# A change to a kernel

A Trainium2 kernel in raw Bass. Each change is traced through the code before it is run; then its result is given, and at the end why.

## The inputs

From the reference program:

~~~python
kernel_name = 'mk_seq_postln_d2_jaxref_r8_5086c0'
~~~

The reference program's inputs, by name, type and shape:

~~~text
L0_attn_x: float32 [16, 256, 128]
L0_attn_log_A: float32 [128, 32]
L0_attn_B_w: float32 [32, 128]
L0_attn_B_b: float32 [32]
L0_attn_C_w: float32 [32, 128]
L0_attn_C_b: float32 [32]
L0_attn_D_skip: float32 [128]
L0_attn_dt_w: float32 [128, 128]
L0_attn_dt_b: float32 [128]
L0_ffn_w_freq_real: float32 [128, 128]
L0_ffn_w_freq_imag: float32 [128, 128]
L0_ffn_bias: float32 [128]
L1_attn_xk: float32 [4, 128, 128]
L1_attn_xv: float32 [4, 128, 128]
L1_attn_time_decay: float32 [128, 1]
L1_attn_time_first: float32 [128, 1]
L1_attn_time_mix_k: float32 [1, 1, 128]
L1_attn_time_mix_v: float32 [1, 1, 128]
L1_attn_time_mix_r: float32 [1, 1, 128]
L1_attn_Wk: float32 [128, 128]
L1_attn_Wv: float32 [128, 128]
L1_attn_Wr: float32 [128, 128]
L1_attn_Wo: float32 [128, 128]
L1_ffn_w_gate: float32 [352, 128]
L1_ffn_w_up: float32 [352, 128]
L1_ffn_w_down: float32 [128, 352]
~~~

## The kernel

This version passes the check below. Parts that the changes do not touch are left out, as marked.

~~~python
from contextlib import ExitStack
import numpy as np
import concourse.bass as bass
from concourse import mybir
F32 = mybir.dt.float32
BF16 = mybir.dt.bfloat16
I32 = mybir.dt.int32
ALU = mybir.AluOpType
ACT = mybir.ActivationFunctionType
AX = mybir.AxisListType
P = 128
BATCH, SEQ = 16, 256
ROWS = BATCH * SEQ
CH = 512
NCH = ROWS // CH
SPC = CH // SEQ
TPC = CH // P
NST = 32
DL = P // NST
NG = P // DL
QD = 4
FF = 352
FT = 88
NFT = FF // FT
FCH = [(0, 128), (128, 128), (256, 96)]
QB = 16
PAD = SEQ + 1
CREDIT = 2
LN_EPS = 1e-5
K_CLAMP, K_EPS = 60.0, 1e-8
EXP_MASK = 0x7F800000
HALF_DOWN = 1.0 - 2.0 ** -24
MAGIC = 1.5 * 2.0 ** 22
(V_DTB, V_BB, V_CB, V_D1, V_DECAY, V_FIRST, V_MK, V_MV, V_MR, V_LOGA) = range(10)
NV = 9 + NG
(W_DT, W_FR, W_FI, W_COS, W_SIN, W_NSIN, W_COSN, W_NSINN, W_ID, W_K, W_V, W_R, W_O) = range(13)
NW = 13
WQN = 2 * NFT * P + FF
NB = 4
NH = 8
HB = 4
NU = 3
G_NORM2, G_NORM1 = 12, 14
LAG = 6
VP_A, VP_W, VP_Z = 5, 23, 33
def ready(c):
    return c + (1 + CREDIT)
def free(c):
    return c + (CREDIT - 1)
def build(nc, xT, vecs, mats, bcw, bias, wq_in, sel_in, red_in, out):
    with ExitStack() as ctx:
        def sb(name, shape, dt=F32):
            return ctx.enter_context(nc.sbuf_tensor(name, shape, dt))
        def sem(name):
            return ctx.enter_context(nc.semaphore(name))
# ... lines 56 to 62 left out
        mat = sb("mat", [P, NW, P])
# ... lines 64 to 73 left out
        wq = sb("wq", [P, WQN])[:, :]
        late = sb("late", [P, 2 * FF + 3 * P])
        wgT, wuT = late[:, 0:FF], late[:, FF:2 * FF]
        wdT = late[:, 2 * FF:].rearrange("p (j d) -> p j d", d=P)
# ... lines 78 to 85 left out
        ARENA = 26 * CH
        arena = sb("arena", [P, ARENA])
        top = [0]
        def work(n):
            a = arena[:, top[0]:top[0] + n]
            top[0] += n
            assert top[0] <= ARENA, top[0]
            return a
# ... lines 94 to 100 left out
        parts = [[part3[i // 3][k][:, i % 3, :] for k in range(2)] for i in range(6)]
# ... lines 102 to 104 left out
        top[0] = 0
        av = [work(CH) for _ in range(NB)]
        ub = [work(CH) for _ in range(NB)]
        hh = [work(CH) for _ in range(NH)]
        pp = [work(CH) for _ in range(NH)]
        sT = work(CH)
        xr2 = work(CH)
        top[0] = 0
        kc = [work(SPC * PAD) for _ in range(2)]
        kv = [work(SPC * PAD) for _ in range(2)]
        kve = [work(CH) for _ in range(2)]
        vc = [work(CH) for _ in range(2)]
        skv = work(SPC * PAD); sk = work(SPC * PAD)
        wkv = work(CH); wk = work(CH); rec = work(CH)
        th = [work(CH) for _ in range(2)]
        o1 = work(CH)
        oT = work(CH)
        top[0] = 0
        x3 = [work(CH) for _ in range(2)]
        xn = work(CH); xp = work(CH); xs = work(CH); xq = work(CH)
        xam = work(CH // QB); xsc = work(CH // QB); xri = work(CH // QB)
        xqT = [work(CH) for _ in range(2)]
        hth = [work(FF) for _ in range(HB)]
        hv = [work(FF) for _ in range(HB)]
        hn = [work(FF) for _ in range(HB)]
        hp = [work(FF) for _ in range(HB)]
        hs = [work(FF) for _ in range(HB)]
        ham = [work(FF // QB) for _ in range(HB)]
        hsc = [work(FF // QB) for _ in range(HB)]
        hri = [work(FF // QB) for _ in range(HB)]
        hqT = [work(3 * P) for _ in range(2)]
        UBANK = (2, 3, 4)
        WBANK = (4, 5, 7)
        bank = [ctx.enter_context(nc.psum_tensor(f"bank{i}", [P, CH], F32)) for i in range(8)]
        s_vec = sem("vec_loaded"); s_mat = sem("mats_loaded"); s_x = sem("x_loaded")
        s_wq = sem("ffn_weights_loaded"); s_sel = sem("selectors_loaded")
        s_out = sem("out_stored")
        s_vprep = sem("vector_prep")
        s_aprep = sem("scalar_prep")
        s_gprep = sem("gpsimd_prep")
        s_pprep = sem("tensor_prep")
        a_mm = sem("a_products")
        a_abs = sem("a_softplus")
        a_ln = sem("a_log")
        a_bc = sem("a_bc_out")
        a_rl = sem("a_relu")
        a_dt = sem("a_dt")
        a_u = sem("a_u")
        a_hi = sem("a_split_scalar")
        a_rd = sem("a_rest_dt")
        a_ru = sem("a_rest_u")
        a_mv = [sem(f"a_parts_moved{k}") for k in range(2)]
        a_sp = sem("a_parts_spread")
        b_dt = sem("b_dt_spread"); b_u = sem("b_u_spread")
        b_a = sem("b_decay"); b_ub = sem("b_drive")
        b_h = sem("b_state"); b_p = sem("b_read"); b_red = sem("b_reduced")
        b_yT = sem("b_y_out"); b_tr = sem("b_rows_ready"); b_rows = sem("b_rows_out")
        chunk_sems = {}
        def csem(name):
            chunk_sems[name] = sem(name)
            return chunk_sems[name]
        n_st = [sem(f"norm{i}_partial") for i in range(4)]
        n_mv = [csem(f"norm{i}_moments") for i in range(4)]
        n_ve = [csem(f"norm{i}_var_eps") for i in range(4)]
        n_rs = [csem(f"norm{i}_rstd") for i in range(4)]
        n_x = [csem(f"norm{i}_applied") for i in range(4)]
        f_tr = csem("x1_transposed"); f_ev = csem("x1_transposed_out"); f_mm = csem("fourier_product")
# ... lines 172 to 181 left out
        def az(c):
            return rows[:, bass.ds(c * TPC, TPC), :]
        def az_flat(c):
            return az(c).rearrange("p t d -> p (t d)")
        block = ctx.enter_context(nc.Block())
        spill = nc.dram_tensor("part_spill", (P, 2, 3, ROWS), BF16, kind="Internal").ap()
        @block.sync
        def _(sp):
# ... lines 190 to 192 left out
            sp.dma_start(bcm[:, :, :], bcw).then_inc(s_mat, 16)
            sp.dma_start(mat[:, :, :], mats).then_inc(s_mat, 16)
            sp.dma_start(xt[:, :], xT).then_inc(s_x, 16)
            sp.dma_start(wq, wq_in).then_inc(s_wq, 16)
            sp.dma_start(rows[0:96, 0:8, :], sel_in).then_inc(s_sel, 16)
            sp.dma_start(red[:, :], red_in).then_inc(s_sel, 16)
# ... lines 199 to 224 left out
        def _(pool):
# ... lines 226 to 232 left out
            def split_u(c, k):
                x = xt[:, bass.ds(c * CH, CH)]
                pool.wait_ge(a_dt, ready(c))
                pool.nop(nofuse=True)
                nc.gpsimd.tensor_tensor(uu[k], dtt[k], x, ALU.mult).then_inc(a_u, 1)
                pool.wait_ge(a_hi, 4 * c + 2)
                pool.wait_ge(a_u, c + 1)
                nc.gpsimd.tensor_tensor(ru[k], uu[k], parts[3][k], ALU.subtract).then_inc(a_ru, 1)
                pool.wait_ge(a_hi, 4 * c + 4)
                pool.wait_ge(a_ru, 2 * c + 1 + 2 * CREDIT)
                nc.gpsimd.tensor_tensor(parts[5][k], ru[k], parts[4][k], ALU.subtract).then_inc(a_ru, 1)
            pool.wait_ge(s_x, 16)
            with pool.Fori(0, NCH - 1, 2) as c:
                for k in range(2):
                    pool.wait_ge(a_mv[k], c * 16 + 16)
# ... lines 248 to 251 left out
            def read(c, g):
                pool.wait_ge(b_h, c * NG + (g + 1 + NH))
                pool.wait_ge(b_red, c * NG + (g + 1))
                pool.nop(nofuse=True)
                nc.gpsimd.tensor_tensor(pp[g % NH], hh[g % NH], crep[:, bass.ds(c * CH, CH)],
                                        ALU.mult).then_inc(b_p, 1)
            def rsqrt(i, c):
                pool.wait_ge(n_ve[i], ready(c))
                nc.gpsimd.tensor_tensor(rstd[:, i, :], ves[:, i, :], nhalf[:, :], ALU.pow).then_inc(n_rs[i], 1)
            def chunk(c, before=True, before2=True):
                for g in range(NG):
                    read(c, g)
                    if g == G_NORM2 + 1 and before2:
                        rsqrt(1, c - 2)
                    if g == G_NORM1 + 1 and before:
                        rsqrt(0, c - 1)
            chunk(0, False, False)
            chunk(1, True, False)
            with pool.Fori(2, NCH) as c:
                chunk(c)
            rsqrt(1, NCH - 2)
            rsqrt(0, NCH - 1)
            rsqrt(1, NCH - 1)
            def seqs(a):
                return a.rearrange("p (s t) -> p s t", s=SPC)
            def key_value(c, k):
                pool.wait_ge(r_kc, ready(c))
                pool.wait_ge(r_vc, ready(c))
                pool.wait_ge(r_skv, free(c))
                pool.wait_ge(r_kve, free(c))
                nc.gpsimd.tensor_tensor(seqs(kv[k])[:, :, 1:PAD], seqs(vc[k]), seqs(kc[k])[:, :, 1:PAD],
                                        ALU.mult).then_inc(r_kv, 1)
            def rwkv(c, k, last=False):
                pool.wait_ge(r_kve, ready(c))
                pool.wait_ge(r_skv, ready(c))
                pool.wait_ge(r_o1, c + CREDIT)
                nc.gpsimd.tensor_tensor(seqs(wkv), seqs(kve[k]), seqs(skv)[:, :, 0:SEQ], ALU.add).then_inc(r_wkv, 1)
                if not last:
                    key_value(c + 1, 1 - k)
                pool.wait_ge(r_rc, ready(c))
                pool.wait_ge(r_o1, ready(c))
                pool.wait_ge(r_mm, c + CREDIT)
                nc.gpsimd.tensor_tensor(oT, o1, rec, ALU.mult).then_inc(r_oT, 1)
            key_value(0, 0)
            rwkv(0, 0)
            with pool.Fori(1, NCH - 2, 2) as c:
                for k in range(2):
                    rsqrt(2, c + k - 1)
                    rwkv(c + k, 1 - k)
            rsqrt(2, NCH - 2)
            rwkv(NCH - 1, 1, last=True)
            rsqrt(2, NCH - 1)
            def blocks(a):
                return a.rearrange("p (b e) -> p b e", e=QB)
            def spread(s):
                return s.unsqueeze(2).to_broadcast([P, s.shape[1], QB])
            def norm_x(c, k):
                pool.wait_ge(x_am, ready(c))
                pool.wait_ge(x_s, c + CREDIT)
                nc.gpsimd.tensor_tensor(blocks(xn), blocks(x3[k]), spread(xri), ALU.mult).then_inc(x_n, 1)
            def quant_x(c):
                pool.wait_ge(x_s, ready(c))
                nc.gpsimd.tensor_tensor(xs, xs, xp, ALU.subtract).then_inc(x_qs, 1)
                pool.wait_ge(x_qs, ready(c))
                pool.wait_ge(x_tr, c + CREDIT)
                nc.gpsimd.tensor_tensor(blocks(xq), blocks(xs), spread(xsc), ALU.mult).then_inc(x_q, 1)
            def norm_h(c, t):
                pool.wait_ge(h_am, c * (3 * TPC) + (3 * t + 3))
                pool.wait_ge(h_s, c * TPC + (t + 1))
                nc.gpsimd.tensor_tensor(blocks(hn[t]), blocks(hv[t]), spread(hri[t]),
                                        ALU.mult).then_inc(h_n, 1)
            def quant_h(c, t):
                pool.wait_ge(h_s, c * TPC + (t + 1 + HB))
                nc.gpsimd.tensor_tensor(hs[t], hs[t], hp[t], ALU.subtract).then_inc(h_qs, 1)
                pool.wait_ge(h_qs, c * TPC + (t + 1))
                nc.gpsimd.tensor_tensor(blocks(hs[t]), blocks(hs[t]), spread(hsc[t]),
                                        ALU.mult).then_inc(h_q, 1)
# ... lines 329 to 351 left out
        def _(act):
            act.wait_ge(s_vec, 16)
            nc.scalar.activation(cst[:, 2:3], vec[:, V_DECAY:V_DECAY + 1], ACT.Exp).then_inc(s_aprep, 1)
            nc.scalar.activation(cst[:, 3:4], vec[:, V_FIRST:V_FIRST + 1], ACT.Exp).then_inc(s_aprep, 1)
            nc.scalar.activation(asc[:, :], vec[:, V_LOGA:V_LOGA + NG], ACT.Exp).then_inc(s_aprep, 1)
            act.wait_ge(s_aprep, 1)
            nc.scalar.activation(cst[:, 4:5], cst[:, 2:3], ACT.Exp, scale=-1.0).then_inc(s_aprep, 1)
            for s in (b_a, b_yT, f_ev, g_ev, g_row, r_vc, r_kc, r_kve, r_th, x_ld, x_ev):
                act.sem_inc(s, CREDIT)
            act.sem_inc(a_bc, 4)
            act.sem_inc(h_ev, 4)
            act.wait_ge(s_pprep, 1)
            nc.scalar.activation(pq[:, :, :], bank[6][:, 0:2 * P].rearrange("p (a b) -> p a b", b=P),
                                 ACT.Copy).then_inc(s_aprep, 1)
            act.wait_ge(s_pprep, 2)
            nc.scalar.activation(mfft[:, :], bank[7][:, 0:P], ACT.Copy).then_inc(s_aprep, 1)
            def bc_out(c, k):
                cols = bass.ds(c * CH, CH)
                act.wait_ge(a_mm, c * 3 + 3)
                nc.scalar.activation(brep[:, cols], bank[2 + k][:, :], ACT.Identity,
                                     bias=vec[:, V_BB:V_BB + 1]).then_inc(a_bc, 1)
                nc.scalar.activation(crep[:, cols], bank[4 + k][:, :], ACT.Identity,
                                     bias=vec[:, V_CB:V_CB + 1]).then_inc(a_bc, 1)
            def softplus(c, k):
                act.wait_ge(a_mm, c * 3 + 1)
                if k == 0:
                    act.wait_ge(s_gprep, 2)
                act.nop(nofuse=True)
                nc.scalar.activation(az(c), bank[k][:, :], ACT.Abs, bias=vec[:, V_DTB:V_DTB + 1]).then_inc(a_abs, 1)
                act.wait_ge(a_abs, 2 * c + 1)
                act.nop(nofuse=True)
                nc.scalar.activation(az(c), az(c), ACT.Exp, scale=-1.0).then_inc(a_abs, 1)
            def split(c, k):
                act.wait_ge(a_dt, ready(c))
                nc.scalar.activation(parts[0][k], dtt[k], ACT.Copy).then_inc(a_hi, 1)
                act.wait_ge(a_u, c + 1)
                nc.scalar.activation(parts[3][k], uu[k], ACT.Copy).then_inc(a_hi, 1)
                act.wait_ge(a_rd, 2 * c + 1)
                nc.scalar.activation(parts[1][k], rdt[k], ACT.Copy).then_inc(a_hi, 1)
                act.wait_ge(a_ru, 2 * c + 1 + 2 * CREDIT)
                nc.scalar.activation(parts[4][k], ru[k], ACT.Copy).then_inc(a_hi, 1)
            with act.Fori(0, NCH - 1, 2) as c:
                for k in range(2):
# ... lines 395 to 402 left out
            with act.Fori(0, NCH - 1, 2) as c:
                for k in range(2):
                    act.wait_ge(a_mv[k], c * 16 + 16)
                    split(c + k, k)
            act.wait_ge(s_vprep, VP_W)
            for k in range(2):
                act.wait_ge(a_mv[k], NCH * 16 + 16)
            def decay(c, g):
                act.wait_ge(b_dt, c * NG + (g + 1))
                act.wait_ge(b_h, c * NG + (g + 1 + NH - NB))
                nc.scalar.activation(
                    av[g % NB].rearrange("p (s t) -> p s t", s=SPC)[:, :, 1:SEQ],
                    bank[g % 2][:, :].rearrange("p (s t) -> p s t", s=SPC)[:, :, 1:SEQ],
                    ACT.Exp, scale=asc[:, g:g + 1]).then_inc(b_a, 1)
            def y_out(c):
                act.wait_ge(b_red, c * NG + (NG + NH))
                act.wait_ge(b_tr, c + CREDIT)
                nc.scalar.activation(sT, bank[5][:, :], ACT.Copy).then_inc(b_yT, 1)
            def x1_out(c):
                act.wait_ge(f_tr, ready(c))
                act.wait_ge(f_mm, c + CREDIT)
                nc.scalar.activation(xT1, bank[6][:, :], ACT.Copy).then_inc(f_ev, 1)
            def x2_rows(c):
                act.wait_ge(n_x[1], ready(c))
                act.nop(nofuse=True)
                nc.scalar.activation(rows[:, bass.ds(c * TPC, TPC), :],
                                     xr2.rearrange("p (t d) -> p t d", d=P), ACT.Copy).then_inc(g_row, 1)
            def x2_out(c):
                act.wait_ge(g_tr, ready(c))
                act.nop(nofuse=True)
                nc.scalar.activation(xt[:, bass.ds(c * CH, CH)], bank[7][:, :], ACT.Copy).then_inc(g_ev, 1)
            def scan_chunk(c, before=True, before2=True):
                for g in range(NG):
                    decay(c, g)
                    if g == 1 and before2:
                        x1_out(c - 2)
                    if g == 4 and before:
                        y_out(c - 1)
                    if g == 28 and before2:
                        x2_rows(c - 2)
                    if g == 31 and before2:
                        x2_out(c - 2)
            scan_chunk(0, False, False)
            scan_chunk(1, True, False)
            with act.Fori(2, NCH) as c:
                scan_chunk(c)
            x1_out(NCH - 2)
            y_out(NCH - 1)
            x2_rows(NCH - 2)
            x2_out(NCH - 2)
            x1_out(NCH - 1)
            x2_rows(NCH - 1)
            x2_out(NCH - 1)
            act.wait_ge(s_pprep, 3)
            nc.scalar.activation(wgT, bank[WBANK[0]][:, 0:FF], ACT.Copy).then_inc(s_aprep, 1)
            nc.scalar.activation(wuT, bank[WBANK[1]][:, 0:FF], ACT.Copy, scale=0.5).then_inc(s_aprep, 1)
            for j, (_, n) in enumerate(FCH):
                nc.scalar.activation(wdT[0:n, j, :], bank[WBANK[2]][0:n, j * P:(j + 1) * P],
                                     ACT.Copy).then_inc(s_aprep, 1)
            def seqs(a):
                return a.rearrange("p (s t) -> p s t", s=SPC)
            def keys(c, k):
                act.wait_ge(r_min, ready(c))
                nc.scalar.activation(seqs(kc[k])[:, :, 1:PAD], seqs(kc[k])[:, :, 1:PAD],
                                     ACT.Exp).then_inc(r_kc, 1)
                act.wait_ge(r_vr, ready(c))
                act.wait_ge(r_kv, free(c))
                nc.scalar.activation(vc[k], bank[1 + 3 * k][:, :], ACT.Copy).then_inc(r_vc, 1)
                act.wait_ge(r_o1, free(c))
                nc.scalar.activation(th[k], bank[2 + 3 * k][:, :], ACT.Tanh, scale=0.5).then_inc(r_th, 1)
                act.wait_ge(r_kv, ready(c))
                act.wait_ge(r_wkv, free(c))
                nc.scalar.activation(seqs(kve[k]), seqs(kv[k])[:, :, 1:PAD], ACT.Copy,
                                     scale=cst[:, 3:4]).then_inc(r_kve, 1)
            act.wait_ge(n_rs[1], ready(NCH - 1))
            with act.Fori(0, NCH - 1, 2) as c:
                for k in range(2):
                    keys(c + k, k)
            def x_evac(c, k):
                act.wait_ge(x_tr, ready(c))
                if not isinstance(c, int) or c > 1:
                    act.wait_ge(h_gu, c * TPC - TPC)
                nc.scalar.activation(xqT[k], bank[0][:, :], ACT.Copy).then_inc(x_ev, 1)
            def load_x(c, k):
                act.wait_ge(n_x[2], ready(c))
                act.wait_ge(x_n, free(c))
                act.nop(nofuse=True)
                nc.scalar.activation(x3[k].rearrange("p (t d) -> p t d", d=P), rows[:, bass.ds(c * TPC, TPC), :],
                                     ACT.Copy).then_inc(x_ld, 1)
            def tanh_g(c, t):
                act.wait_ge(h_gu, c * TPC + (t + 1))
                act.wait_ge(h_t, c * TPC + (t + 1))
                nc.scalar.activation(hth[t], bank[1 + t % 2][:, 0:FF], ACT.Tanh, scale=0.5).then_inc(h_th, 1)
            def h_evac(c, t):
                act.wait_ge(h_tr, c * TPC + (t + 1 + HB))
                act.wait_ge(h_dn, c * TPC + (t + 1))
                nc.scalar.activation(hqT[t % 2][:, 0:2 * P], bank[5][:, 0:2 * P], ACT.Copy).then_inc(h_ev, 1)
                nc.scalar.activation(hqT[t % 2][0:96, 2 * P:3 * P], bank[5][0:96, 2 * P:3 * P],
                                     ACT.Copy).then_inc(h_ev, 1)
            def ffn(c, k, cur=True, prev=True, following=True):
                for t in range(TPC):
# ... lines 504 to 526 left out
        def _(dve):
# ... lines 528 to 534 left out
            def step(ins):
                prep[0] += 1
                ins.then_inc(s_vprep, 1)
            nc.vector.memset(onesr[:, :], 1.0).then_inc(s_vprep, 1)
            prep[0] = 1
            dve.wait_ge(s_vec, 16)
            dve.wait_ge(s_aprep, 4)
            step(nc.vector.tensor_scalar(asc[:, :], asc[:, :], -1.0, None, ALU.mult))
            step(nc.vector.tensor_scalar(cst[:, 8:11], vec[:, V_MK:V_MR + 1], -1.0, 1.0, ALU.mult, ALU.add))
            step(nc.vector.tensor_scalar(cst[:, 11:12], vec[:, V_D1:V_D1 + 1], 1.0, None, ALU.add))
            dve.wait_ge(s_vprep, prep[0])
            dve.wait_ge(s_mat, 32)
            step(nc.vector.tensor_scalar(diag[:, :], mat[:, W_ID, :], cst[:, 11:12], None, ALU.mult))
# ... lines 548 to 554 left out
            step(nc.vector.memset(qz[:, :, :], 0.0))
            dve.wait_ge(s_vprep, prep[0])
            step(nc.vector.tensor_scalar(qz[:, :, 1:PAD], qz[:, :, 1:PAD], cst[:, 4:5], None, ALU.add))
            def relu(c):
                return relu_all[:, bass.ds(c * CH, CH)]
            def positive(c, k):
                dve.wait_ge(a_abs, 2 * c + 1)
                nc.vector.tensor_scalar(relu(c), bank[k][:, :], vec[:, V_DTB:V_DTB + 1], 0.0,
                                        ALU.add, ALU.max).then_inc(a_rl, 1)
            def softplus(c, k):
                dve.wait_ge(a_ru, 2 * c + 2)
                dve.wait_ge(a_ln, c + 1)
                dve.wait_ge(a_rl, ready(c))
                nc.vector.tensor_tensor(dtt[k], relu(c), az_flat(c), ALU.add).then_inc(a_dt, 1)
            def split(c, k):
                dve.wait_ge(a_hi, 4 * c + 1)
                dve.wait_ge(a_dt, ready(c))
                nc.vector.tensor_tensor(rdt[k], dtt[k], parts[0][k], ALU.subtract).then_inc(a_rd, 1)
                dve.wait_ge(a_hi, 4 * c + 3)
                dve.wait_ge(a_rd, 2 * c + 1)
                nc.vector.tensor_tensor(parts[2][k], rdt[k], parts[1][k], ALU.subtract).then_inc(a_rd, 1)
            with dve.Fori(0, NCH - 1, 2) as c:
                for k in range(2):
# ... lines 578 to 583 left out
            def blocks(a):
                return a.rearrange("p (b e) -> p b e", e=QB)
            def spread(s):
                return s.unsqueeze(2).to_broadcast([P, s.shape[1], QB])
            dve.wait_ge(s_wq, 16)
            def after(ins):
                step(ins)
                dve.wait_ge(s_vprep, prep[0])
            after(nc.vector.tensor_reduce(wam, blocks(wq), AX.X, ALU.max, apply_absolute_value=True))
            after(nc.vector.tensor_scalar(wsc, wam, 1.0 / 6.0, 1e-12, ALU.mult, ALU.max))
# ... lines 594 to 604 left out
            for i in range(NB):
                step(nc.vector.memset(av[i].rearrange("p (s t) -> p s t", s=SPC)[:, :, 0:1], 0.0))
            dve.wait_ge(s_vprep, prep[0])
            def drive(c, g):
                dve.wait_ge(b_u, c * NG + (g + 1))
                nc.vector.tensor_tensor(ub[g % NB], bank[UBANK[g % NU]][:, :], brep[:, bass.ds(c * CH, CH)],
                                        ALU.mult).then_inc(b_ub, 1)
            def scan(c, g):
                dve.wait_ge(b_ub, c * NG + (g + 1 + NB))
                dve.wait_ge(b_a, c * NG + (g + 1 + 2))
                dve.wait_ge(b_p, c * NG + (g + 1))
                nc.vector.tensor_tensor_scan(hh[g % NH], av[g % NB], ub[g % NB], 0.0,
                                             ALU.mult, ALU.add).then_inc(b_h, 1)
            def tile(a, t):
                return a[:, t * P:(t + 1) * P]
            def row(c, t):
                return rows[:, bass.ds(c * TPC + t, 1), :].rearrange("p a d -> p (a d)")
            def moments(i, c, src):
                for t in range(TPC):
                    nc.vector.bn_stats(st6[:, t, :], tile(src, t)).then_inc(n_st[i], 1)
                dve.wait_ge(n_st[i], c * TPC + TPC)
                dve.nop(nofuse=True)
                for t in range(TPC):
                    ins = nc.vector.bn_aggr(mvs[:, i, t, :], st6[:, t, :])
                ins.then_inc(n_mv[i], 1)
                dve.wait_ge(n_mv[i], ready(c))
                nc.vector.tensor_scalar(ves[:, i, :], mvs[:, i, :, 1], LN_EPS, None, ALU.add).then_inc(n_ve[i], 1)
            def apply(i, c, src, dst):
                dve.wait_ge(n_rs[i], ready(c))
                dve.nop(nofuse=True)
                for t in range(TPC):
                    ins = nc.vector.tensor_scalar(dst(t), tile(src, t), mvs[:, i, t, 0:1], rstd[:, i, t:t + 1],
                                                  ALU.subtract, ALU.mult)
                ins.then_inc(n_x[i], 1)
            def moments1(c):
                dve.wait_ge(b_tr, ready(c))
                dve.nop(nofuse=True)
                moments(0, c, bank[6])
            def moments2(c):
                dve.wait_ge(f_mm, ready(c))
                dve.nop(nofuse=True)
                moments(1, c, bank[7])
            def apply1(c):
                dve.wait_ge(f_tr, c + CREDIT)
                apply(0, c, bank[6], lambda t: tile(xr1, t))
            def apply2(c):
                dve.wait_ge(g_tr, c + CREDIT)
                dve.wait_ge(g_row, c + CREDIT)
                apply(1, c, bank[7], lambda t: tile(xr2, t))
            def chunk(c, before=True, before2=True):
                drive(c, 0)
                for g in range(NG):
                    if g + 1 < NG:
                        drive(c, g + 1)
                    scan(c, g)
                    if g == G_NORM2 and before2:
                        moments2(c - 2)
                    if g == G_NORM1 and before:
                        moments1(c - 1)
                    if g == G_NORM2 + 9 and before2:
                        apply2(c - 2)
                    if g == G_NORM1 + 10 and before:
                        apply1(c - 1)
            chunk(0, False, False)
            chunk(1, True, False)
            with dve.Fori(2, NCH) as c:
                chunk(c)
            moments2(NCH - 2)
            moments1(NCH - 1)
            apply2(NCH - 2)
            apply1(NCH - 1)
            moments2(NCH - 1)
            apply2(NCH - 1)
            def seqs(a):
                return a.rearrange("p (s t) -> p s t", s=SPC)
            for a in (*kc, *kv):
                step(nc.vector.memset(seqs(a)[:, :, 0:1], 0.0))
            dve.wait_ge(s_vprep, prep[0])
            decay_row = qz[:, :, :].rearrange("p s t -> p (s t)")
            def clamp(c, k):
                dve.wait_ge(r_k, ready(c))
                dve.wait_ge(r_kv, free(c))
                nc.vector.tensor_scalar(seqs(kc[k])[:, :, 1:PAD], seqs(bank[3 * k][:, :]), K_CLAMP, None,
                                        ALU.min).then_inc(r_min, 1)
            def rwkv(c, k, first=False, last=False):
                dve.wait_ge(r_kc, ready(c))
                nc.vector.tensor_tensor_scan(sk, decay_row, kc[k], 0.0, ALU.mult, ALU.add).then_inc(r_sk, 1)
                dve.wait_ge(r_kv, ready(c))
                dve.wait_ge(r_wkv, c + CREDIT)
                nc.vector.tensor_tensor_scan(skv, decay_row, kv[k], 0.0, ALU.mult, ALU.add).then_inc(r_skv, 1)
                dve.wait_ge(r_sk, ready(c))
                nc.vector.scalar_tensor_tensor(seqs(wk), seqs(kc[k])[:, :, 1:PAD], cst[:, 3:4],
                                               seqs(sk)[:, :, 0:SEQ], ALU.mult, ALU.add).then_inc(r_wk, 1)
                if not last:
                    clamp(c + 1, 1 - k)
                dve.wait_ge(r_wk, ready(c))
                nc.vector.tensor_scalar(wk, wk, K_EPS, None, ALU.add).then_inc(r_wke, 1)
                if not first:
                    dve.wait_ge(r_mm, c + CREDIT)
                    dve.nop(nofuse=True)
                    moments(2, c - 1, bank[7 - k])
                dve.wait_ge(r_wke, ready(c))
                dve.wait_ge(r_oT, c + CREDIT)
                nc.vector.reciprocal(rec, wk).then_inc(r_rc, 1)
                dve.wait_ge(r_wkv, ready(c))
                dve.wait_ge(r_th, ready(c))
                nc.vector.scalar_tensor_tensor(o1, th[k], 1.0, wkv, ALU.add, ALU.mult).then_inc(r_o1, 1)
                if not first:
                    apply(2, c - 1, bank[7 - k], lambda t: row(c - 1, t))
            clamp(0, 0)
            rwkv(0, 0, first=True)
            with dve.Fori(1, NCH - 2, 2) as c:
                rwkv(c, 1)
                rwkv(c + 1, 0)
            rwkv(NCH - 1, 1, last=True)
            dve.wait_ge(r_mm, ready(NCH - 1))
            moments(2, NCH - 1, bank[7])
            apply(2, NCH - 1, bank[7], lambda t: row(NCH - 1, t))
            def max_x(c, k):
                dve.wait_ge(x_ld, ready(c))
                dve.wait_ge(x_q, c + CREDIT)
                nc.vector.tensor_reduce(xam, blocks(x3[k]), AX.X, ALU.max, apply_absolute_value=True).then_inc(x_c, 1)
                dve.wait_ge(x_c, 2 * c + 1)
                nc.vector.tensor_scalar(xsc, xam, 1.0 / 6.0, 1e-12, ALU.mult, ALU.max).then_inc(x_c, 1)
                dve.wait_ge(x_c, 2 * c + 2)
                nc.vector.reciprocal(xri, xsc).then_inc(x_am, 1)
            def round_x(c):
                dve.wait_ge(x_n, ready(c))
                nc.vector.tensor_single_scalar(xp.bitcast(I32), xn.bitcast(I32), EXP_MASK,
                                               ALU.bitwise_and).then_inc(x_r, 1)
                dve.wait_ge(x_r, 2 * c + 1)
                nc.vector.tensor_scalar(xp, xp, 1.0, MAGIC, ALU.max, ALU.mult).then_inc(x_r, 1)
                dve.wait_ge(x_r, 2 * c + 2)
                nc.vector.scalar_tensor_tensor(xs, xn, HALF_DOWN, xp, ALU.mult, ALU.add).then_inc(x_s, 1)
            def gate_and_round(gate, rounded):
                if gate:
                    c, t = gate
                    dve.wait_ge(h_th, c * TPC + (t + 1))
                    dve.wait_ge(h_q, c * TPC + (t + 1))
                    nc.vector.scalar_tensor_tensor(hv[t], hth[t], 1.0, bank[1 + t % 2][:, 0:FF], ALU.add,
                                                   ALU.mult).then_inc(h_t, 1)
                if rounded:
# ... lines 747 to 750 left out
                if gate:
                    dve.wait_ge(h_t, c * TPC + (t + 1 + HB))
                    nc.vector.tensor_tensor(hv[t], hv[t], bank[3 + t % 2][:, 0:FF], ALU.mult).then_inc(h_v, 1)
                if rounded:
                    dve.wait_ge(h_c, cr * (2 * TPC) + (2 * r + 1))
# ... lines 756 to 793 left out
        def _(pe):
# ... lines 795 to 799 left out
            def mm(o, lhsT, rhs, start=True, stop=True, **kw):
                return nc.tensor.matmul(o, lhsT, rhs, start=start, stop=stop, **kw)
# ... lines 802 to 805 left out
            mm(bank[6][:, P:2 * P], mat[:, W_FI, :], mat[:, W_COS, :], True, False)
            mm(bank[6][:, P:2 * P], mat[:, W_FR, :], mat[:, W_NSIN, :], False, True).then_inc(s_pprep, 1)
            pe.wait_ge(s_aprep, 5)
            mm(bank[7][:, 0:P], pq[:, 0, :], mat[:, W_COSN, :], True, False)
            mm(bank[7][:, 0:P], pq[:, 1, :], mat[:, W_NSINN, :], False, False)
            mm(bank[7][:, 0:P], ident, ident, False, True).then_inc(s_pprep, 1)
            pe.wait_ge(s_x, 16)
            with pe.Fori(0, NCH - 1, 2) as c:
                for k in range(2):
                    x = xt[:, bass.ds((c + k) * CH, CH)]
                    pe.wait_ge(a_rl, c + (k + 1))
                    pe.wait_ge(a_bc, (c + k) * 2 + 2)
                    mm(bank[k][:, :], mat[:, W_DT, :], x).then_inc(a_mm, 1)
                    mm(bank[2 + k][:, :], bcm[:, 0, :], x).then_inc(a_mm, 1)
                    mm(bank[4 + k][:, :], bcm[:, 1, :], x).then_inc(a_mm, 1)
# ... lines 821 to 824 left out
            pe.wait_ge(a_bc, 2 * NCH + 4)
            pe.wait_ge(s_vprep, VP_A)
            pe.wait_ge(s_gprep, 2)
            def spread_group(c, g):
                gl, q = divmod(g, QD)
                cols = bass.ds(c * CH, CH)
                pe.wait_ge(b_a, c * NG + (g + 1))
                mm(bank[g % 2][:, :], sel[:, gl, :], dt3[:, q, cols]).then_inc(b_dt, 1)
                pe.wait_ge(b_ub, c * NG + (g + (3 if g < 2 else 2)))
                mm(bank[UBANK[g % NU]][:, :], sel[:, gl, :], u3[:, q, cols]).then_inc(b_u, 1)
            def reduce_group(c, g):
                gl, q = divmod(g, QD)
                if g == 0:
                    pe.wait_ge(b_yT, c + CREDIT)
                    mm(bank[5][:, :], diag[:, :], xt[:, bass.ds(c * CH, CH)], True, False,
                       skip_group_check=True)
                pe.wait_ge(b_p, c * NG + (g + 1 + NH))
                r = red[:, 28 - 4 * gl:60 - 4 * gl]
                ins = mm(bank[5][32 * q:32 * q + 32, :], r, pp[g % NH], False, gl == 7,
                         skip_group_check=True)
                ins.then_inc(b_red, 1)
            def transpose4(o, src):
                for t in range(TPC):
                    ins = nc.tensor.transpose(o[:, t * P:(t + 1) * P], src[:, t * P:(t + 1) * P], ident)
                return ins
            def to_rows(c):
                pe.wait_ge(b_yT, ready(c))
                pe.wait_ge(f_ev, c + CREDIT)
                transpose4(bank[6], sT).then_inc(b_tr, 1)
            def x1_transpose(c):
                pe.wait_ge(n_x[0], ready(c))
                transpose4(bank[6], xr1).then_inc(f_tr, 1)
            def fourier(c):
                pe.wait_ge(f_ev, ready(c))
                pe.wait_ge(g_ev, c + CREDIT)
                for t in range(TPC):
                    o = bank[7][:, t * P:(t + 1) * P]
                    mm(o, onesr[:, :], biasr[:, :], True, False)
                    ins = mm(o, xT1[:, t * P:(t + 1) * P], mfft[:, :], False, True)
                ins.then_inc(f_mm, 1)
            def x2_transpose(c):
                pe.wait_ge(n_x[1], ready(c))
                transpose4(bank[7], xr2).then_inc(g_tr, 1)
            def chunk(c, before=True, before2=True, last=False):
                for g in range(NG):
                    if g + LAG < NG:
                        spread_group(c, g + LAG)
                    elif not last:
                        spread_group(c + 1, g + LAG - NG)
                    reduce_group(c, g)
                    if g == 2 and before2:
                        fourier(c - 2)
                    if g == 4 and before:
                        to_rows(c - 1)
                    if g == G_NORM2 + 10 and before2:
                        x2_transpose(c - 2)
                    if g == G_NORM1 + 11 and before:
                        x1_transpose(c - 1)
            for g in range(LAG):
                spread_group(0, g)
            chunk(0, False, False)
            chunk(1, True, False)
            with pe.Fori(2, NCH - 1) as c:
                chunk(c)
            chunk(NCH - 1, last=True)
            fourier(NCH - 2)
            to_rows(NCH - 1)
            x2_transpose(NCH - 2)
            x1_transpose(NCH - 1)
            fourier(NCH - 1)
            x2_transpose(NCH - 1)
            pe.wait_ge(s_vprep, VP_W)
            pe.wait_ge(g_ev, ready(NCH - 1))
            for i in range(2):
                for j in range(NFT):
                    nc.tensor.transpose(bank[WBANK[i]][:, j * FT:(j + 1) * FT],
                                        wq[0:FT, (i * NFT + j) * P:(i * NFT + j + 1) * P], mat[0:FT, W_ID, 0:FT])
            for j, (f, n) in enumerate(FCH):
                ins = nc.tensor.transpose(bank[WBANK[2]][0:n, j * P:(j + 1) * P],
                                          wq[:, 2 * NFT * P + f:2 * NFT * P + f + n], ident)
            ins.then_inc(s_pprep, 1)
            def seqs(a):
                return a.rearrange("p (s t) -> p s t", s=SPC)
            def products(c, k):
                x = xt[:, bass.ds(c * CH, CH)]
                pe.wait_ge(g_ev, ready(c))
                for i in range(3):
                    if i == 0:
                        pe.wait_ge(r_min, free(c))
                    elif i == 1:
                        pe.wait_ge(r_vc, free(c))
                    else:
                        pe.wait_ge(r_th, free(c))
                    mm(bank[3 * k + i][:, :], wmix[:, 2 * i, :], x, True, False, skip_group_check=True)
                    ins = mm(seqs(bank[3 * k + i][:, :])[:, :, 1:SEQ], wmix[:, 2 * i + 1, :],
                             seqs(x)[:, :, 0:SEQ - 1], False, True, skip_group_check=True)
                    if i == 0:
                        ins.then_inc(r_k, 1)
                ins.then_inc(r_vr, 1)
            def row(c, t):
                return rows[:, bass.ds(c * TPC + t, 1), :].rearrange("p a d -> p (a d)")
            def output(c, k):
                pe.wait_ge(g_row, ready(c))
                pe.wait_ge(n_x[2], free(c))
                for t in range(TPC):
                    o = bank[6 + k][:, t * P:(t + 1) * P]
                    mm(o, ident, row(c, t), True, False)
                    if t == 0:
                        pe.wait_ge(r_oT, ready(c))
                    ins = mm(o, oT[:, t * P:(t + 1) * P], mat[:, W_O, :], False, True)
                ins.then_inc(r_mm, 1)
            pe.wait_ge(s_aprep, 11)
            products(0, 0)
            with pe.Fori(0, NCH - 2, 2) as c:
                for k in range(2):
                    products(c + k + 1, 1 - k)
                    output(c + k, k)
            products(NCH - 1, 1)
            output(NCH - 2, 0)
            output(NCH - 1, 1)
            pe.wait_ge(r_vc, ready(NCH - 1))
            pe.wait_ge(r_th, ready(NCH - 1))
            pe.wait_ge(n_x[2], ready(NCH - 1))
            def transpose3(c):
                pe.wait_ge(x_q, ready(c))
                pe.wait_ge(x_ev, c + CREDIT)
                for t in range(TPC):
                    ins = nc.tensor.transpose(bank[0][:, t * P:(t + 1) * P], xq[:, t * P:(t + 1) * P], ident)
                ins.then_inc(x_tr, 1)
            def gate_up(c, k, t):
                b = t % 2
                if t == 0:
                    pe.wait_ge(x_ev, ready(c))
                pe.wait_ge(h_v, c * TPC + (t - 1 + HB))
                xqt = xqT[k][:, t * P:(t + 1) * P]
                mm(bank[1 + b][:, 0:FF], xqt, wgT)
                mm(bank[3 + b][:, 0:FF], xqt, wuT).then_inc(h_gu, 1)
            def transpose_h(c, t):
                pe.wait_ge(h_q, c * TPC + (t + 1 + HB))
                pe.wait_ge(h_ev, c * (2 * TPC) + (2 * t + 4))
                for j, (f, n) in enumerate(FCH):
                    ins = nc.tensor.transpose(bank[5][0:n, j * P:(j + 1) * P], hs[t][:, f:f + n], ident)
                ins.then_inc(h_tr, 1)
            def down(c, k, t):
                if t == 0:
                    pe.wait_ge(n_x[3], free(c))
                o = bank[6 + k][:, t * P:(t + 1) * P]
                mm(o, ident, row(c, t), True, False)
                pe.wait_ge(h_ev, c * (2 * TPC) + (2 * t + 2 + 4))
                for j, (f, n) in enumerate(FCH):
                    ins = mm(o, hqT[t % 2][0:n, j * P:(j + 1) * P], wdT[0:n, j, :], False, j == len(FCH) - 1)
                ins.then_inc(h_dn, 1)
# ... lines 977 to 1000 left out
def program(nc, ins, out):
    build(nc, ins["xT"], ins["vecs"], ins["mats"], ins["bcw"], ins["bias"], ins["wq"], ins["sel"], ins["red"],
          out.rearrange("s (h p) d -> p (s h) d", p=P))
def constants():
    i = np.arange(P)
    ang = 2.0 * np.pi * ((i[:, None] * i[None, :]) % P) / P
    cos, sin = np.cos(ang), np.sin(ang)
    tables = [t.astype(np.float32) for t in (cos, sin, -sin, cos / P, -sin / P, np.eye(P))]
    sel = np.zeros((3, NST, NG // QD, DL, NST), np.float32)
    red = np.zeros((DL, NST, 60), np.float32)
    for dl in range(DL):
        red[dl, :, 28 + dl] = 1.0
        for gl in range(NG // QD):
            sel[:, DL * gl + dl, gl, dl, :] = 1.0
    return tables, sel.reshape(3 * NST, NG // QD, P), red.reshape(P, 60)
def layout(v):
    tables, sel, red = constants()
    col = lambda a: np.asarray(a).reshape(-1, 1)
    rep = lambda a: np.tile(np.asarray(a).reshape(-1, 1), (DL, 1))
# ... lines 1020 to 1027 left out
    bcw = np.stack([np.tile(t("L0_attn_B_w"), (1, DL)), np.tile(t("L0_attn_C_w"), (1, DL))], axis=1)
    wq = np.zeros((P, WQN), np.float32)
# ... lines 1030 to 1035 left out
def kernel(**inputs):
# ... lines 1037 to 1039 left out
    arrays, ins = {}, {}
    for name, a in layout(inputs).items():
        a = np.ascontiguousarray(a)
        arrays[f"in_{name}"] = a
        ins[name] = nc.dram_tensor(f"in_{name}", a.shape, mybir.dt.from_np(a.dtype), kind="ExternalInput").ap()
    out = nc.dram_tensor("out_rows", (BATCH, SEQ, P), F32, kind="ExternalOutput").ap()
# ... lines 1046 to 1049 left out
~~~

## The check

Each version is built for the chip and then run in the instruction-level simulator with its race detector on. The run must end, and the outputs must be finite and agree with the reference within bounds. A version can fail by a data race, a semaphore race, a deadlock, NaN or inf, wrong values, a read of memory that it has not written, or a refusal by the build. The simulator fills memory that was never written with NaN and refuses most reads of bytes that still belong to an earlier tile.

## Change 1, to the kernel above

~~~diff
--- before.py
+++ after.py
@@ -134,7 +134,6 @@
         hri = [work(FF // QB) for _ in range(HB)]
         hqT = [work(3 * P) for _ in range(2)]
         UBANK = (2, 3, 4)
-        WBANK = (4, 5, 7)
         bank = [ctx.enter_context(nc.psum_tensor(f"bank{i}", [P, CH], F32)) for i in range(8)]
         s_vec = sem("vec_loaded"); s_mat = sem("mats_loaded"); s_x = sem("x_loaded")
         s_wq = sem("ffn_weights_loaded"); s_sel = sem("selectors_loaded")
@@ -271,7 +270,6 @@
                 chunk(c)
             rsqrt(1, NCH - 2)
             rsqrt(0, NCH - 1)
-            rsqrt(1, NCH - 1)
             def seqs(a):
                 return a.rearrange("p (s t) -> p s t", s=SPC)
             def key_value(c, k):
@@ -294,6 +292,7 @@
                 nc.gpsimd.tensor_tensor(oT, o1, rec, ALU.mult).then_inc(r_oT, 1)
             key_value(0, 0)
             rwkv(0, 0)
+            rsqrt(1, NCH - 1)
             with pool.Fori(1, NCH - 2, 2) as c:
                 for k in range(2):
                     rsqrt(2, c + k - 1)
@@ -448,17 +447,6 @@
                 scan_chunk(c)
             x1_out(NCH - 2)
             y_out(NCH - 1)
-            x2_rows(NCH - 2)
-            x2_out(NCH - 2)
-            x1_out(NCH - 1)
-            x2_rows(NCH - 1)
-            x2_out(NCH - 1)
-            act.wait_ge(s_pprep, 3)
-            nc.scalar.activation(wgT, bank[WBANK[0]][:, 0:FF], ACT.Copy).then_inc(s_aprep, 1)
-            nc.scalar.activation(wuT, bank[WBANK[1]][:, 0:FF], ACT.Copy, scale=0.5).then_inc(s_aprep, 1)
-            for j, (_, n) in enumerate(FCH):
-                nc.scalar.activation(wdT[0:n, j, :], bank[WBANK[2]][0:n, j * P:(j + 1) * P],
-                                     ACT.Copy).then_inc(s_aprep, 1)
             def seqs(a):
                 return a.rearrange("p (s t) -> p s t", s=SPC)
             def keys(c, k):
@@ -474,8 +462,22 @@
                 act.wait_ge(r_wkv, free(c))
                 nc.scalar.activation(seqs(kve[k]), seqs(kv[k])[:, :, 1:PAD], ACT.Copy,
                                      scale=cst[:, 3:4]).then_inc(r_kve, 1)
-            act.wait_ge(n_rs[1], ready(NCH - 1))
-            with act.Fori(0, NCH - 1, 2) as c:
+            keys(0, 0)
+            x2_rows(NCH - 2)
+            x2_out(NCH - 2)
+            x1_out(NCH - 1)
+            act.wait_ge(s_pprep, 3)
+            nc.scalar.activation(wgT, bank[6][:, 0:FF], ACT.Copy).then_inc(s_aprep, 1)
+            x2_rows(NCH - 1)
+            x2_out(NCH - 1)
+            act.wait_ge(s_pprep, 4)
+            nc.scalar.activation(wuT, bank[7][:, 0:FF], ACT.Copy, scale=0.5).then_inc(s_aprep, 1)
+            act.wait_ge(s_pprep, 5)
+            for j, (_, n) in enumerate(FCH):
+                nc.scalar.activation(wdT[0:n, j, :], bank[6][0:n, j * P:(j + 1) * P],
+                                     ACT.Copy).then_inc(s_aprep, 1)
+            keys(1, 1)
+            with act.Fori(2, NCH - 1, 2) as c:
                 for k in range(2):
                     keys(c + k, k)
             def x_evac(c, k):
@@ -669,14 +671,12 @@
             chunk(1, True, False)
             with dve.Fori(2, NCH) as c:
                 chunk(c)
+            def seqs(a):
+                return a.rearrange("p (s t) -> p s t", s=SPC)
             moments2(NCH - 2)
             moments1(NCH - 1)
-            apply2(NCH - 2)
-            apply1(NCH - 1)
-            moments2(NCH - 1)
-            apply2(NCH - 1)
-            def seqs(a):
-                return a.rearrange("p (s t) -> p s t", s=SPC)
+            dve.wait_ge(b_p, NCH * NG + NH)
+            dve.wait_ge(b_red, NCH * NG + NH)
             for a in (*kc, *kv):
                 step(nc.vector.memset(seqs(a)[:, :, 0:1], 0.0))
             dve.wait_ge(s_vprep, prep[0])
@@ -712,7 +712,11 @@
                 if not first:
                     apply(2, c - 1, bank[7 - k], lambda t: row(c - 1, t))
             clamp(0, 0)
+            apply2(NCH - 2)
+            apply1(NCH - 1)
             rwkv(0, 0, first=True)
+            moments2(NCH - 1)
+            apply2(NCH - 1)
             with dve.Fori(1, NCH - 2, 2) as c:
                 rwkv(c, 1)
                 rwkv(c + 1, 0)
@@ -887,22 +891,6 @@
             with pe.Fori(2, NCH - 1) as c:
                 chunk(c)
             chunk(NCH - 1, last=True)
-            fourier(NCH - 2)
-            to_rows(NCH - 1)
-            x2_transpose(NCH - 2)
-            x1_transpose(NCH - 1)
-            fourier(NCH - 1)
-            x2_transpose(NCH - 1)
-            pe.wait_ge(s_vprep, VP_W)
-            pe.wait_ge(g_ev, ready(NCH - 1))
-            for i in range(2):
-                for j in range(NFT):
-                    nc.tensor.transpose(bank[WBANK[i]][:, j * FT:(j + 1) * FT],
-                                        wq[0:FT, (i * NFT + j) * P:(i * NFT + j + 1) * P], mat[0:FT, W_ID, 0:FT])
-            for j, (f, n) in enumerate(FCH):
-                ins = nc.tensor.transpose(bank[WBANK[2]][0:n, j * P:(j + 1) * P],
-                                          wq[:, 2 * NFT * P + f:2 * NFT * P + f + n], ident)
-            ins.then_inc(s_pprep, 1)
             def seqs(a):
                 return a.rearrange("p (s t) -> p s t", s=SPC)
             def products(c, k):
@@ -933,13 +921,33 @@
                         pe.wait_ge(r_oT, ready(c))
                     ins = mm(o, oT[:, t * P:(t + 1) * P], mat[:, W_O, :], False, True)
                 ins.then_inc(r_mm, 1)
+            def weights(o, parts):
+                for at, n, src, m in parts:
+                    ins = nc.tensor.transpose(o[0:n, at:at + m], src, mat[0:m, W_ID, 0:m])
+                ins.then_inc(s_pprep, 1)
+            pe.wait_ge(b_a, NCH * NG + CREDIT)
+            pe.wait_ge(b_ub, NCH * NG + NB)
+            pe.wait_ge(s_vprep, VP_W)
+            products(0, 0)
+            fourier(NCH - 2)
+            to_rows(NCH - 1)
+            products(1, 1)
+            x2_transpose(NCH - 2)
+            x1_transpose(NCH - 1)
+            fourier(NCH - 1)
+            pe.wait_ge(f_ev, ready(NCH - 1))
+            weights(bank[6], [(j * FT, P, wq[0:FT, j * P:(j + 1) * P], FT) for j in range(NFT)])
+            x2_transpose(NCH - 1)
+            pe.wait_ge(g_ev, ready(NCH - 1))
+            weights(bank[7], [(j * FT, P, wq[0:FT, (NFT + j) * P:(NFT + j + 1) * P], FT) for j in range(NFT)])
+            pe.wait_ge(s_aprep, 7)
+            weights(bank[6], [(j * P, n, wq[:, 2 * NFT * P + f:2 * NFT * P + f + n], P)
+                              for j, (f, n) in enumerate(FCH)])
             pe.wait_ge(s_aprep, 11)
-            products(0, 0)
-            with pe.Fori(0, NCH - 2, 2) as c:
+            with pe.Fori(0, NCH - 3, 2) as c:
                 for k in range(2):
-                    products(c + k + 1, 1 - k)
+                    products(c + k + 2, k)
                     output(c + k, k)
-            products(NCH - 1, 1)
             output(NCH - 2, 0)
             output(NCH - 1, 1)
             pe.wait_ge(r_vc, ready(NCH - 1))
~~~

### Trace

1. The diff, hunk by hunk.
 - `WBANK` is removed.
 - Pool: `rsqrt(1, NCH - 1)` moves from before `key_value(0, 0)` to after `rwkv(0, 0)` (n_ve[1], n_rs[1], ves, rstd).
 - Act: the tail x2_rows(6), x2_out(6), x1_out(7), x2_rows(7), x2_out(7) and the weight copies now follow `keys(0, 0)`. Weights come through banks 6, 7, 6 with s_pprep 3, 4, 5. `keys(1, 1)` comes next, and the loop starts at 2. The n_rs[1] wait goes.
 - DVE: apply2(6) and apply1(7) move after `clamp(0, 0)`. moments2(7) and apply2(7) move after `rwkv(0, 0, first=True)`. Waits on b_p and b_red precede the kc/kv memsets.
 - PE: products(0,0) and products(1,1) are interleaved with the norm tail. `weights` is called three times, and the loop issues products two chunks ahead of output.

2. Do the early products overwrite scan banks? products(0,0) writes banks 0, 1, 2 and products(1,1) writes banks 3, 4, 5. Act reads banks 0/1 in `decay`; `pe.wait_ge(b_a, NCH * NG + CREDIT)` = 258 is all 256 decays plus the credit of 2. DVE reads banks 2, 3, 4 in `drive`; `pe.wait_ge(b_ub, NCH * NG + NB)` = 260 covers them. Bank 5 is read by y_out(7); to_rows(7) waits b_yT >= ready(7) = 10 on PE before products(1,1). All three groups are ordered.

3. Does the phase-C arena overlay live scan data? In elements: av 0-2048, ub 2048-4096, hh 4096-8192, pp 8192-12288, sT 12288-12800, xr2 12800-13312. Phase C: kc 0-1028, kv to 2056, kve to 3080, vc to 4104, skv to 4618, sk to 5132, wkv to 5644, wk to 6156, rec to 6668, th to 7692, o1 to 8204, oT to 8716. sT and xr2 are not reached, so late norm work can share the time. For the rest, DVE waits b_p >= 264 (all reads of hh, hence all scans) and b_red >= 264 (all PE reads of pp) before its memsets. Act's first arena write follows `act.wait_ge(r_min, ready(c))`, which comes from clamp(0) after those waits. Pool waits r_kc. The overlay is closed.

4. Banks 6 and 7 in the tail. fourier(7) on bank 7 waits g_ev >= 9, which is x2_out(6). weights on bank 6 waits f_ev >= 10, so x1_out(7) has read it, and DVE's apply1(7) finished before x1_transpose(7) through n_x[0]. weights on bank 7 waits g_ev >= 10. The second use of bank 6 waits s_aprep >= 7: prep gives 6 (3 exps, 1 exp, pq, mfft) and wgT makes 7. wuT is 8, wdT is 9, 10, 11, and `pe.wait_ge(s_aprep, 11)` precedes output on banks 6/7. The counts agree, and TensorE matmuls complete in program order according to the Trainium skill's TensorE page. `weights` identity slices are mat[0:88, ..., 0:88] and mat[0:128, ..., 0:128], matching the input partitions.

5. Can Act start keys(0,0)? It needs clamp(0) on DVE. DVE gets there through moments2(6) (fourier(6) on PE, needing f_ev 9 from x1_out(6), which Act issues before keys) and moments1(7) (to_rows(7), needing y_out(7), also before keys). The last part of keys(0,0) waits r_kv >= ready(0) = 3 from Pool's key_value(0,0). Pool first runs rsqrt(1,6) and rsqrt(0,7), fed by those two moments, then key_value(0,0), which needs r_kc and r_vc at 3 from the earlier parts of keys(0,0). keys(0,0) completes.

6. Does Pool get through rwkv(0,0)? It waits r_kve 3, r_skv 3 (DVE rwkv(0), fed by r_kc and r_kv) and r_o1 2, and issues wkv. Then comes `if not last: key_value(c + 1, 1 - k)`, that is key_value(1, 1). Its first line is `pool.wait_ge(r_kc, ready(c))` with ready(1) = 1 + 3 = 4. r_kc holds the credit of 2 plus one from keys(0,0), so 3. Only keys(1,1) on Act raises it to 4.

7. When does Act reach keys(1,1)? After keys(0,0): x2_rows(6) and x2_out(6) (apply2(6) and x2_transpose(6) are available), x1_out(7), s_pprep 3, the wgT copy, then x2_rows(7). That begins `act.wait_ge(n_x[1], ready(c))` = 10. The credit of 2 and applies 0 to 6 give 9, so apply2(7) is required.

8. Can DVE supply apply2(7)? `apply` waits `n_rs[i], ready(c)` = 10. Pool's contributions to n_rs[1] are chunks 0 to 5 inside the scan loop and chunk 6 after it: 7 plus 2 = 9. The tenth is `rsqrt(1, NCH - 1)`, now placed after `rwkv(0, 0)` on Pool. Pool is a single instruction stream and is stopped inside rwkv(0,0) at the r_kc wait of step 6.

9. Does some other path break the circle? The cycle is: Pool key_value(1) waits for Act keys(1,1); Act x2_rows(7) waits for DVE apply2(7); DVE waits for Pool rsqrt(1,7); Pool has that behind key_value(1). All four positions are static code outside loops. The credit size is fixed by `ready(c)` = c + 1 + CREDIT, and an extra count would already let each consumer run one chunk early. In the old order rsqrt(1,7) stood before key_value(0,0), so the ring did not exist. PE is no help either: after weights on bank 6 it stops at x2_transpose(7), on the same n_x[1] >= 10. DVE itself gets past clamp(1,1) (r_k 4 from products(1,1)) and o1, and through moments2(7), then stops at apply2(7). The ring holds on every schedule.

10. Remaining places. In the PE loop `Fori(0, NCH - 3, 2)` gives c = 0, 2, 4: products 2 to 7 with outputs 0 to 5, then outputs 6 and 7. Act's loop gives keys 2 to 7. The trip counts are whole. Buffers aliased in lines left out, such as xr1 and xT1, cannot be checked; wgT is written only after s_pprep 3, behind fourier(7) on PE.

11. Forecast: steps 2 to 4 show the shared banks and arena ordered, so no race is expected ahead of the stop. The four-engine wait of step 9 is certain and is met near the start of the second phase, with Pool at r_kc 3 of 4 and DVE at n_rs[1] 9 of 10. The run should hang.

Verdict before the run: it deadlocks (chance of passing: 3 in 100).

### Result

The version deadlocked.

~~~text
DeadlockException: Deadlock detected!
simulate(): machine quiescent with 27 timeline(s) still parked — deadlock:
  core 0 I-1779: parked on SemWait { wait: SyncWait { sync_type: semaphore, id: 150, ant_name: Some("norm1_applied"), wait_mode: sem_ge_imm, wait_value: Some(10), wait_reg: None }, receive_overhead_ns: 4 }
  core 0 I-231: parked on SemWait { wait: SyncWait { sync_type: semaphore, id: 152, ant_name: Some("norm3_applied"), wait_mode: sem_ge_reg, wait_value: None, wait_reg: Some("SP_tmp_228") }, receive_overhead_ns: 0 }
  core 0 I-3084: parked on SemWait { wait: SyncWait { sync_type: semaphore, id: 146, ant_name: Some("norm1_rstd"), wait_mode: sem_ge_imm, wait_value: Some(10), wait_reg: None }, receive_overhead_ns: 11 }
  core 0 I-5064: parked on SemWait { wait: SyncWait { sync_type: semaphore, id: 150, ant_name: Some("norm1_applied"), wait_mode: sem_ge_imm, wait_value: Some(10), wait_reg: None }, receive_overhead_ns: 29 }
[cut]
~~~

## Trying a fix

Step 9 found this ring: `norm1_applied` and `norm1_rstd` are parked at 10, one above the 9 counted in steps 7 and 8; Pool's wait is cut. `rsqrt(1, NCH - 1)` must follow `wkv`, which DVE needs before `moments2(NCH - 1)`, yet precede `key_value(1, 1)`.

~~~diff
--- before.py
+++ after.py
@@ -292,6 +292,7 @@
                 nc.gpsimd.tensor_tensor(oT, o1, rec, ALU.mult).then_inc(r_oT, 1)
             key_value(0, 0)
-            rwkv(0, 0)
+            rwkv(0, 0, last=True)
             rsqrt(1, NCH - 1)
+            key_value(1, 1)
             with pool.Fori(1, NCH - 2, 2) as c:
                 for k in range(2):
~~~

`last=True` only skips the nested `key_value`. Chunk 0's `wkv` and `oT` need nothing from chunk 1's key-value product, so DVE reaches `moments2(NCH - 1)`, Pool supplies the tenth `n_rs[1]`, and Act reaches `keys(1, 1)`. `key_value(1, 1)` is still issued once, so the `r_kv` counts stay whole. The risk is a hidden fault in the rearranged tail, such as an alias in left-out lines; it looks moderate. Chance of passing: 83 in 100.

The patched version passed the check.

The pass confirms that placing `rsqrt(1, NCH - 1)` between `wkv` and `key_value(1, 1)` cures the ring; it was not run on a chip. `key_value(1, 1)` loses its overlap with chunk 0's DVE tail, as it now follows `oT`. The try's "must follow `wkv`... yet precede `key_value(1, 1)`" is too strong in its second half: `keys(1, 1)` could instead move ahead of `x2_rows(NCH - 1)` on Act.

## Why change 1 failed

An in-order stream that stops at a wait holds back everything behind it, so a ring of waits, each with its producer behind the next wait, cannot clear. The Trainium skill's PSUM page calls the ScalarE, VectorE and GpSimdE queues strict FIFO. Before the change, Pool issued `rsqrt(1, NCH - 1)` ahead of all second-phase work. A chip should hang too: the Trainium skill's page on debugging hangs names an unsatisfiable set of semaphore waits as a cause.

The trace in hindsight. The forecast was right, by the real cause. Steps 6 to 8 decided it, and their counts hold.

Step 11's "four-engine wait of step 9" is false: the ring that step 9 lists has three engines, Pool, Act and DVE. PE is parked on `n_x[1]`, but nothing in the ring waits for it at that point.

The credits of 2 on `n_x[1]` and `n_rs[1]` in steps 7 and 8 rest on left-out lines; the printed `ready` arithmetic and the parked value 10 agree with them. Step 10's doubt about buffers in left-out lines is not settled by the deadlock itself, but the patched version keeps the same bank and arena reuse and met no race.

To carry over. When a tail step of one phase is moved behind a next-phase step that prefetches the following chunk, follow that prefetch's wait through each other engine's program order, and check that no engine reaches its producer only after needing the moved step, directly or through another engine.
